# A change to a kernel

A Trainium2 kernel in raw Bass. Each change is traced through the code before it is run; then its result is given, and at the end why.

## The inputs

From the reference program:

~~~python
kernel_name = 'mk_gnn_ffn_d1_gnn_r16_3cc95a'
~~~

The reference program's inputs, by name, type and shape:

~~~text
x: float32 [625, 768]
src: int32 [10000]
dst: int32 [10000]
L0_gnn_W1: float32 [768, 768]
L0_gnn_b1: float32 [768]
L0_gnn_W2: float32 [768, 768]
L0_gnn_b2: float32 [768]
L0_ffn_ln1_g: float32 [768]
L0_ffn_ln1_b: float32 [768]
L0_ffn_ln2_g: float32 [768]
L0_ffn_ln2_b: float32 [768]
L0_ffn_Wq: float32 [12, 768, 64]
L0_ffn_Wk: float32 [12, 768, 64]
L0_ffn_Wv: float32 [12, 768, 64]
L0_ffn_Wp: float32 [768, 768]
L0_ffn_bp: float32 [768]
L0_ffn_Wg: float32 [768, 8]
L0_ffn_W1: float32 [8, 768, 3072]
L0_ffn_b1: float32 [8, 3072]
L0_ffn_W2: float32 [8, 3072, 768]
L0_ffn_b2: float32 [8, 768]
~~~

## The kernel

This version passes the check below. Parts that the changes do not touch are left out, as marked.

~~~python
from contextlib import ExitStack
import concourse.bass as bass
from concourse import mybir
F32 = mybir.dt.float32
F32R = mybir.dt.float32r
BF16 = mybir.dt.bfloat16
F16 = mybir.dt.float16
I32 = mybir.dt.int32
U32 = mybir.dt.uint32
ALU = mybir.AluOpType
ACT = mybir.ActivationFunctionType
AX = mybir.AxisListType.X
N, D = 625, 768
NE = 10000
H, HS = 12, 64
E, DF = 8, 3072
EPS = 1e-5
P = 125
C = N // P
HALF = 314
NP = 2 * HALF
DC = D // 128
HB = D // 2
PAIRS = H // 2
BIG = 4096
DECODE_BUSY, DEG_BUSY = 40, 10
EC = NE // P
EU = 4
GROUPS = [8, 8, EC // EU - 16]
RADIX = 4096
CAP = 128
K_OVER = N // CAP
TILES = E + K_OVER
CH = 3 * D
FCH = DF // (CH // DC)
FW = CH // DC
JW = FW // 128
SCH = 2 * FCH
AHEAD = 3
SLOTS = 4
RAWS = 4
GNN1, GNN2, WV, WQ, WK, WP = range(6)
FRONT = 12
PAIR_FRONT = {(0, 1): 8, (0, 3): 9, (1, 1): 10}
F_SLOTS, F_RAWS = 3, 2
F_SLOT = (0, 1, 2, 0, 1, 2, 0, 3, 1, 2, 0, 1)
E_SLOT = 2
def pairs(hi_lo_a, hi_lo_b):
    (ah, al), (bh, bl) = hi_lo_a, hi_lo_b
    return ((ah, bh), (ah, bl), (al, bh))
def build(nc, x, src, dst, gW1, gb1, gW2, gb2, ln1_g, ln1_b, ln2_g, ln2_b,
          Wq, Wk, Wv, Wp, bp, Wg, W1, b1, W2, b2, out):
    ctx = ExitStack()
    with ctx:
        def sb(name, shape, dt, stack=ctx):
            return stack.enter_context(nc.sbuf_tensor(name, shape, dt))
        def sem(name):
            return ctx.enter_context(nc.semaphore(name))
        def region(name, size, *variants):
            made = {}
            for variant in variants:
                with ExitStack() as s:
                    for n, shape, dt in variant:
                        made[n] = sb(n, shape, dt, s)
            sb(name, [128, size], F32)
            return made
        x1_d = nc.dram_tensor("x1_d", (N, D), F32, kind="Internal").ap()
        xf_d = nc.dram_tensor("xf_d", (N, D), F32, kind="Internal").ap()
        hs_d = nc.dram_tensor("hs_d", ((TILES + 1) * CAP, D), F32, kind="Internal").ap()
        ys_d = nc.dram_tensor("ys_d", ((TILES + 1) * CAP, D), F32, kind="Internal").ap()
# ... lines 71 to 73 left out
        before = sb("before", [P, P], BF16)
# ... lines 75 to 108 left out
        RB = 7680
# ... lines 110 to 143 left out
        S, ohs, ohd = R0["S"], R0["ohs"], R0["ohd"]
# ... lines 145 to 154 left out
        Sd = (R2["Sh"], R2["Sl"])
        k_ = (R2["kh"], R2["kl"])
        x2, base = R2["x2"], R2["base"]
        xs, tmp, b1r = R3["xs"], R3["tmp"], R3["b1r"]
# ... lines 159 to 163 left out
        ps = ctx.enter_context(nc.psum_tensor("ps", [128, 8, 512], F32))
        def two(b, rows_=128):
            return ps[0:rows_, b:b + 2, 0:HALF]
        def wide(b, rows_):
            return ps[0:rows_, b:b + 2, 0:HB]
        def halves(t):
            return t.rearrange("p (a b) -> p a b", a=2)
        def blocks(b, rows_, n, width=128):
            flat = ps[0:rows_, b:b + 2, :].rearrange("p a b -> p (a b)")
            return flat[:, 0:n * 128].rearrange("p (n w) -> p n w", w=128)[:, :, 0:width]
        def turned_parts(u):
            c, nb = u % C, min(u % C + 1, 4)
            parts = [(blocks(4 + u % 2, P, nb, P), 0, nb)]
            if c == 4:
                parts.append((ps[0:P, 6:7, 384:384 + P], 4, 1))
            return parts
        def score_banks(u):
            h, c = divmod(u, C)
            return (c + 2 * (h % 2)) % 4
        def score_rows(u):
            b = score_banks(u)
            if u % C < 4:
                return ps[0:P, b, :]
            return ps[0:P, b:b + 2, :].rearrange("p a b -> p (a b)")
        UNITS = H * C
# ... lines 189 to 196 left out
        s_var, s_root = sem("variances_made"), sem("roots_made")
        s_vec, s_act = sem("vector_steps"), sem("scalar_steps")
        s_ef, s_oh, s_ohused = sem("edge_columns"), sem("onehots_made"), sem("onehots_used")
        s_cint, s_cdec, s_cadd = sem("counts_read"), sem("counts_decoded"), sem("counts_added")
# ... lines 201 to 210 left out
        s_tr, s_trh, s_trl, s_pv, s_pvh, s_pvl = (sem(n) for n in (
            "probs_turned", "probs_hi", "probs_lo", "heads_done", "heads_hi", "heads_lo"))
        s_ptz = sem("probs_padded")
        s_wp, s_x2, s_base, s_n2, s_n2T, s_h2T, s_gate = (sem(n) for n in (
            "attn_projected", "x2_made", "base_made", "n2_made", "n2_turned", "h2T_made", "gates_done"))
# ... lines 216 to 232 left out
        def wview(t):
            return t[:, :].rearrange("p (c f) -> p c f", c=3)
        class Count:
            def __init__(self, eng, s):
                self.eng, self.s, self.n = eng, s, 0
            def __call__(self, ins):
                self.n += 1
                ins.then_inc(self.s, 1)
                self.eng.wait_ge(self.s, self.n)
        def split(n):
            return (s_flo0, n) if n <= F_SLOTS else (s_flo, n - F_SLOTS)
        USED = {GNN1: (s_xw, C), GNN2: (s_xw, 2 * C), WV: (s_pj, C), WQ: (s_pj, C + PAIRS),
                WK: (s_pj, C + 2 * PAIRS), WP: (s_wp, C)}
        def slot_free(n):
            earlier = [m for m in range(n) if F_SLOT[m] == F_SLOT[n]]
            return USED[earlier[-1] // 2] if earlier else (s_agg, 2 * DC) if n >= F_SLOTS else None
        def raw_value(n):
            total = 0
            for m in range(n % F_RAWS, n + 1, F_RAWS):
                total += 48 if m // 2 in (WQ, WK, WV) else 16
            return total
        FULL = [raw_value(FRONT - 2), raw_value(FRONT - 1), 0, 0]
        block = ctx.enter_context(nc.Block())
        @block.sync
        def _(sp):
# ... lines 258 to 267 left out
            for n in range(FRONT):
# ... lines 269 to 272 left out
                if m in (WQ, WK, WV):
                    for c in range(3):
                        sp.dma_start(wview(r)[:, c, :].rearrange("p (h s) -> p h s", h=H),
                                     head(mats[m])[3 * half + c]).then_inc(s_raw[n % F_RAWS], 16)
                else:
                    sp.dma_start(wview(r), mat(mats[m])[:, 3 * half:3 * half + 3, :]
# ... lines 279 to 308 left out
        def _(g):
            step = Count(g, s_pool)
            gp = nc.gpsimd
            gp.iota(iota16[:, :], pattern=[[1, 626]], base=0, channel_multiplier=0,
                    allow_small_or_imprecise_dtypes=True).then_inc(s_const, 1)
            step(gp.memset(ident[:, :], 0.0))
            gp.affine_select(out=ident[:, :], in_=ident[:, :], compare_op=ALU.not_equal, fill=1.0,
# ... lines 316 to 331 left out
            gp.iota(iota8[:, :], pattern=[[1, E]], base=0, channel_multiplier=0,
                    allow_small_or_imprecise_dtypes=True).then_inc(s_const, 1)
            gp.iota(capk[:, :], pattern=[[CAP, K_OVER]], base=CAP, channel_multiplier=0,
                    allow_small_or_imprecise_dtypes=True).then_inc(s_const, 1)
            def add_counts(gr):
                g.wait_ge(s_cdec, gr + 1)
                gp.tensor_tensor(S[:, :, 0:HALF], S[:, :, 0:HALF], clo[:, :, :], ALU.add)
                gp.tensor_tensor(S[:, :, HALF:NP], S[:, :, HALF:NP], chi[:, :, :], ALU.add).then_inc(s_cadd, 1)
# ... lines 340 to 359 left out
            g.dma_start(tok(xf_d), xf[:, :, :]).then_inc(s_xfst, 16)
            g.wait_ge(s_sc, UNITS)
            g.wait_ge(s_xfst, 16)
            g.wait_ge(s_x1st, 16)
# ... lines 364 to 372 left out
            for c in range(C):
                g.indirect_dma_start(out=hs_d[:, :], out_offset=bass.IndirectOffsetOnAxis(ap=slot[:, c:c + 1], axis=0),
                                     in_=n2[:, c, :], in_offset=None).then_inc(s_scat, 16)
            g.wait_ge(s_scat, 16 * C)
            g.dma_start(hs[0:CAP, :], hs_d[0:CAP, :]).then_inc(s_hs, 16)
            g.wait_ge(s_base, C)
            for c in range(C):
                g.indirect_dma_start(out=x2[:, c, :], out_offset=None, in_=b2[:, :],
                                     in_offset=bass.IndirectOffsetOnAxis(ap=eidx[:, c:c + 1], axis=0)
                                     ).then_inc(s_b2g, 16)
            def tile(t):
                g.wait_ge(s_hgT, t + 1)
                g.dma_start(hs[0:CAP, :], hs_d[bass.ds((t + 1) * CAP, CAP), :]).then_inc(s_hs, 16)
                g.wait_ge(s_yev, 2 * t + 2)
                g.dma_start(ys_d[bass.ds(t * CAP, CAP), :], ysb[0:CAP, :]).then_inc(s_yst, 16)
# ... lines 388 to 398 left out
            for c in range(C):
                g.indirect_dma_start(out=x2[:, c, :], out_offset=None, in_=ys_d[:, :],
                                     in_offset=bass.IndirectOffsetOnAxis(ap=slot1[:, c:c + 1], axis=0)
                                     ).then_inc(s_yg, 16)
            g.wait_ge(s_yg, 16 * C)
        @block.scalar
        def _(a):
            act = nc.scalar
            def hi(out_, in_, s, func=ACT.Copy):
                act.activation(out_, in_, func).then_inc(s, 1)
            roots = [0]
            def root_of(n=1):
                roots[0] += 1
                a.wait_ge(s_var, roots[0])
                act.activation(root[:, 0:n], var[:, 0:n], ACT.Sqrt).then_inc(s_root, 1)
            def front(n):
                if n >= F_SLOTS:
                    a.wait_ge(*slot_free(n))
                a.wait_ge(s_raw[n % F_RAWS], raw_value(n))
                hi(front_w[F_SLOT[n]][0][:, :], raw[n % F_RAWS][:, :], s_fhi)
# ... lines 419 to 423 left out
            for g in range(len(GROUPS)):
# ... lines 425 to 428 left out
                if g == 0:
                    front(0)
                    a.wait_ge(s_misc, 1)
                    act.activation(lnT[:, :], ps[:, 6, 0:4 * DC], ACT.Copy).then_inc(s_miscev, 1)
                    act.activation(b1T[:, :], ps[:, 6, 128:320], ACT.Copy).then_inc(s_miscev, 1)
                if g == 1:
                    front(1)
            for c in range(C):
                a.wait_ge(s_S, C)
                act.activation(Sd[0][:, c, :], S[:, c, :], ACT.Copy).then_inc(s_Shi, 1)
            root_of(C)
            root_of(C)
            for c in range(C):
                a.wait_ge(s_ln0, c + 1)
                hi(xn[0][:, c, :], tmp[:, c % 2, :], s_xnh)
            front(2)
            def agg(r):
                for m in range(DC):
                    a.wait_ge(s_agg, r * DC + m + 1)
                    if not r and not m:
                        a.wait_ge(s_Slo, C)
                        a.wait_ge(s_zero, 16 * (TILES + 1 + K_OVER))
                    hi(halves(ag[0][:, m, :]), two(2 * (m % 2)), s_aggh)
            agg(0)
            for c in range(C):
                a.wait_ge(s_t, c + 1)
                hi(xn[0][:, c, :], tmp[:, c % 2, :], s_hh)
            front(3)
            front(4)
            agg(1)
            def h_turned(c):
                a.wait_ge(s_n1T, c + 1)
                if c >= 2:
                    a.wait_ge(s_hTl, c - 1)
                for m in range(DC):
                    act.activation(aff[c % 2][:, m, :], blocks(2 * (c % 2), 128, DC, P)[:, m, :], ACT.Identity,
                                   scale=lnT[:, m:m + 1], bias=lnT[:, DC + m:DC + m + 1]).then_inc(s_aff, 1)
                a.wait_ge(s_aff, DC * (c + 1))
                hi(hT[0][:, :, c * P:(c + 1) * P], aff[c % 2][:, :, :], s_hTh)
            def v_out(c):
                a.wait_ge(s_pj, c + 1)
                if not c:
                    a.wait_ge(s_x1st, 16)
                hi(v[0][:, c, :].rearrange("p (a b) -> p a b", a=2), wide(4 + 2 * (c % 2), P), s_pjh)
            for i in range(C + 1):
                root_of(2)
                if i >= 3:
                    h_turned(i - 3)
                if i == 4:
                    front(5)
            h_turned(3)
            v_out(0)
            h_turned(4)
            v_out(1)
            front(6)
            v_out(2)
            front(7)
            v_out(3)
            v_out(4)
            def pair_out(r, m):
                a.wait_ge(s_pj, C + r * PAIRS + m + 1)
                if not r and not m:
                    a.wait_ge(s_xfst, 16)
                hi(halves((q, k_)[r][0][:, m, :]), two(2 * (m % 2)), s_pjh)
            for r in range(2):
                for m in range(PAIRS):
                    pair_out(r, m)
                    if (r, m) in PAIR_FRONT:
                        front(PAIR_FRONT[r, m])
            front(11)
            def split_hi(n, t):
                if isinstance(t, int) and n < SLOTS:
                    a.wait_ge(*USED[WK if n == 0 else WP])
                else:
                    a.wait_ge(s_used, SCH * t + n + 1 - SLOTS)
                a.wait_ge(s_raw[n % RAWS], (SCH // RAWS * 16) * t + FULL[n % RAWS] + 16 * (n // RAWS + 1))
                hi(whi[n % SLOTS][:, :], raw[n % RAWS][:, :], s_mhi)
            def turned(u):
                h, c = divmod(u, C)
                a.wait_ge(s_tr, u + 1)
                if u == 0:
                    a.wait_ge(s_ptz, 1)
                elif c == 0 and h or c == 2 and h:
                    a.wait_ge(s_pv, 2 * h - 1 + c // 2)
                for place, b0, nb in turned_parts(u):
                    ins = act.activation(pT[0][:, b0:b0 + nb, c * P:(c + 1) * P], place, ACT.Copy)
                ins.then_inc(s_trh, 1)
            def head_out(h):
                r0 = 64 * (h % 2)
                a.wait_ge(s_pv, 2 * h + 2)
                hi(halves(q[0][r0:r0 + 64, h // 2, :]), ps[r0:r0 + 64, 6:8, 0:HALF], s_pvh)
            for i in range(UNITS + 5):
                if 3 <= i < UNITS + 3:
                    turned(i - 3)
                if i < UNITS:
                    c = i % C
                    n = (c + 1) * P + (c + 1) % 2
# ... lines 526 to 528 left out
                    act.activation(pr[:, i % 3, 0:n], score_rows(i)[:, 0:n], ACT.Exp, bias=negmax[:, i % 2, :],
                                   scale=float(D) ** -0.5, accum_out=ssum[:, i % 2, :]).then_inc(s_ex, 1)
                if i >= 9 and (i - 9) % C == 0:
                    head_out((i - 9) // C)
            split_hi(0, 0)
            def h2_turned(c):
                a.wait_ge(s_n2T, c + 1)
                for m in range(DC):
                    act.activation(h2T[:, m, c * P:(c + 1) * P], blocks(0, 128, DC, P)[:, m, :], ACT.Identity,
                                   scale=lnT[:, 2 * DC + m:2 * DC + m + 1],
                                   bias=lnT[:, 3 * DC + m:3 * DC + m + 1]).then_inc(s_h2T, 1)
            for c in range(C):
                if c == C - 1:
                    split_hi(1, 0)
                root_of()
                if c >= 1:
                    h2_turned(c - 1)
# ... lines 546 to 549 left out
            def tile_in(n_in, n_a):
                a.wait_ge(s_hgT, n_in)
                for m in range(DC):
                    act.activation(hgf[:, m, :], blocks(6, 128, DC, CAP)[:, m, :], ACT.Identity,
                                   scale=lnT[:, 2 * DC + m:2 * DC + m + 1],
                                   bias=lnT[:, 3 * DC + m:3 * DC + m + 1]).then_inc(s_hga, 1)
                a.wait_ge(s_hga, n_a)
                hi(hg[0][:, :, :], hgf[:, :, :], s_hgh)
            tile_in(1, DC)
            def tile(t, first):
                for k in range(SCH):
                    if k == 0:
                        for n in range(3 if first else 0, 3):
                            split_hi(n, t)
                        if not first:
                            a.wait_ge(s_used, SCH * t)
                            a.wait_ge(s_yst, 16 * t)
# ... lines 567 to 578 left out
                    if k == FCH + 2:
                        tile_in(t + 2, DC * t + 2 * DC)
            tile(0, True)
            with a.Fori(1, E) as t:
                tile(t, False)
# ... lines 584 to 592 left out
        def _(d):
            dve = nc.vector
            step = Count(d, s_vec)
            def lo(out_, in_, hi_, s, relu=False):
                if relu:
                    dve.scalar_tensor_tensor(out_, in_, 0.0, hi_, ALU.max, ALU.subtract).then_inc(s, 1)
                else:
                    dve.tensor_tensor(out_, in_, hi_, ALU.subtract).then_inc(s, 1)
            def front(n):
                d.wait_ge(s_fhi, n + 1)
                w_hi, w_lo = front_w[F_SLOT[n]]
                lo(w_lo[:, :], raw[n % F_RAWS][:, :], w_hi[:, :], s_flo)
            def rsqrt(in_, by, op, out_, n):
                rsqrts[0] += 1
                dve.tensor_scalar(var[:, 0:n], in_, by, None, op).then_inc(s_var, 1)
                d.wait_ge(s_root, rsqrts[0])
                step(dve.reciprocal(root[:, 0:n], root[:, 0:n]))
                step(dve.tensor_tensor(newt[:, 0:n], root[:, 0:n], root[:, 0:n], ALU.mult))
                step(dve.tensor_tensor(newt[:, 0:n], newt[:, 0:n], var[:, 0:n], ALU.mult))
                step(dve.tensor_scalar(newt[:, 0:n], newt[:, 0:n], -0.5, 1.5, ALU.mult, ALU.add))
                step(dve.tensor_tensor(out_, newt[:, 0:n], root[:, 0:n], ALU.mult))
            rsqrts = [0]
            def norm(out_, in_):
                dve.bn_stats(stats[:, 0, 0, :], in_[:, 0:HB])
                step(dve.bn_stats(stats[:, 0, 1, :], in_[:, HB:D]))
                step(dve.bn_aggr(mv[:, :], stats[:, 0, :, :]))
                rsqrt(mv[:, 1:2], EPS, ALU.add, rstd[:, :], 1)
                return dve.tensor_scalar(out_, in_, mv[:, 0:1], rstd[:, :], ALU.subtract, ALU.mult)
# ... lines 621 to 624 left out
            step(dve.tensor_copy(ef[:, 0:2, :], ei[:, :, :]))
            step(dve.tensor_scalar(ef[:, 2, :], ef[:, 1, :], float(HALF), None, ALU.is_ge))
            step(dve.scalar_tensor_tensor(ef[:, 3, :], ef[:, 2, :], -float(HALF), ef[:, 1, :], ALU.mult, ALU.add))
            step(dve.tensor_scalar(ef[:, 2, :], ef[:, 2, :], float(RADIX - 1), 1.0, ALU.mult, ALU.add))
            def onehots(i, first):
                for j in range(EU):
                    at = bass.ds(i * EU + j, 1)
                    if not first:
                        d.wait_ge(s_ohused, EU * i + j - (EU - 1))
                    dve.tensor_scalar(ohs[:, j, :], iota16[:, :], ef[:, 0, at], None, ALU.is_equal)
                    dve.tensor_scalar(ohd[:, j, :], iota16[:, 0:HALF], ef[:, 3, at], ef[:, 2, at],
                                      ALU.is_equal, ALU.mult).then_inc(s_oh, 1)
            def decode(g):
                d.wait_ge(s_cint, g + 1)
                if g:
                    d.wait_ge(s_cadd, g)
                dve.tensor_scalar(clo[:, :, :], cint[:, :, :], RADIX - 1, None, ALU.bitwise_and)
                dve.tensor_scalar(chi[:, :, :], cint[:, :, :], 12, None, ALU.logical_shift_right).then_inc(s_cdec, 1)
            d.wait_ge(s_const, 9)
            dve.tensor_copy(onesr[:, :], onesb[:, 0:2]).then_inc(s_busy, 1)
            at = 0
            for g, steps in enumerate(GROUPS):
                if g == 0:
                    onehots(0, True)
                    with d.Fori(1, steps) as i:
                        onehots(i, False)
                else:
                    with d.Fori(at, at + steps) as i:
                        onehots(i, False)
# ... lines 654 to 674 left out
            deg = ps[0:P, 5, 0:2 * C].rearrange("p (c o) -> p c o", o=2)[:, :, 0]
            dve.tensor_scalar(dtmp[:, 0, :], deg, 0.0, None, ALU.is_gt)
            rsqrt(deg, 1.0, ALU.max, dtmp[:, 1, :], C)
            step(dve.tensor_tensor(dinv[:, :], dtmp[:, 0, :], dtmp[:, 1, :], ALU.mult))
            dve.tensor_tensor(rx[:, 1, :], rx[:, 0, :], dinv[:, :], ALU.mult).then_inc(s_dinv, 1)
            step(dve.reduce_max(mv[:, 0:1], deg, AX))
            dve.tensor_scalar(big[:, 0:1], mv[:, 0:1], float(BIG), None, ALU.is_ge).then_inc(s_big, 1)
            d.wait_ge(s_dinv, 1)
            for c in range(C + 1):
# ... lines 684 to 694 left out
            def agg(r):
                for m in range(DC):
                    d.wait_ge(s_aggh, r * DC + m + 1)
                    lo(halves(ag[1][:, m, :]), two(2 * (m % 2)), halves(ag[0][:, m, :]), s_aggl)
            agg(0)
            d.wait_ge(s_bc, 32)
            for c in range(C):
# ... lines 702 to 707 left out
                d.wait_ge(s_tb, c + 1)
                dve.tensor_scalar(tmp[:, c % 2, :], tmp[:, c % 2, :], 0.0, dinv[:, c:c + 1], ALU.max, ALU.mult
                                  ).then_inc(s_t, 1)
                d.wait_ge(s_hh, c + 1)
                lo(xn[1][:, c, :], tmp[:, c % 2, :], xn[0][:, c, :], s_hl)
            front(3)
            front(4)
            agg(1)
            d.wait_ge(s_xb, C)
            def h_turned(c):
                rows_ = slice(c * P, (c + 1) * P)
                d.wait_ge(s_hTh, c + 1)
                lo(hT[1][:, :, rows_], aff[c % 2][:, :, :], hT[0][:, :, rows_], s_hTl)
            def v_out(c):
                d.wait_ge(s_pjh, c + 1)
                lo(v[1][:, c, :].rearrange("p (a b) -> p a b", a=2), wide(4 + 2 * (c % 2), P),
                   v[0][:, c, :].rearrange("p (a b) -> p a b", a=2), s_pjl)
            for i in range(C + 1):
                if i < C:
                    d.wait_ge(s_xw, C + i + 1)
                    dve.scalar_tensor_tensor(xs[:, i, :].rearrange("p (a b) -> p a b", a=2), wide(4 + 2 * (i % 2), P),
                                             dinv[:, i:i + 1], xs[:, i, :].rearrange("p (a b) -> p a b", a=2),
                                             ALU.mult, ALU.add).then_inc(s_x1, 1)
                norms = [(1, xf[:, i - 1, :], n1[:, i - 1, :], s_n1)] if i else []
                norms += [(0, xs[:, i, :], xf[:, i, :], s_xf)] if i < C else []
                for k, in_, _, _ in norms:
                    if k == 0:
                        d.wait_ge(s_x1, i + 1)
                    elif i:
                        d.wait_ge(s_xf, i)
                    for half in range(2):
                        ins = dve.bn_stats(stats[:, k, half, :], in_[:, half * HB:(half + 1) * HB])
                step(ins)
                for k, _, _, _ in norms:
                    ins = dve.bn_aggr(mvx[:, k, :], stats[:, k, :, :])
                step(ins)
                k0, k1 = min(n[0] for n in norms), max(n[0] for n in norms) + 1
                rsqrt(mvx[:, k0:k1, 1], EPS, ALU.add, rx[:, 0, k0:k1], k1 - k0)
                d.wait_ge(s_vec, step.n)
                for k, in_, out_, s_ in norms:
                    dve.tensor_scalar(out_, in_, mvx[:, k, 0:1], rx[:, 0, k:k + 1], ALU.subtract, ALU.mult
                                      ).then_inc(s_, 1)
                if i >= 3:
                    h_turned(i - 3)
                if i == 4:
                    front(5)
            h_turned(3)
            v_out(0)
            h_turned(4)
            for i in range(2):
                dve.memset(hT[i][:, :, N:NP].bitcast(F32), 0.0).then_inc(s_pad, 1)
            v_out(1)
            front(6)
            v_out(2)
            front(7)
            v_out(3)
            v_out(4)
            def pair_out(r, m):
                d.wait_ge(s_pjh, C + r * PAIRS + m + 1)
                lo(halves((q, k_)[r][1][:, m, :]), two(2 * (m % 2)), halves((q, k_)[r][0][:, m, :]), s_pjl)
            for r in range(2):
                for m in range(PAIRS):
                    pair_out(r, m)
                    if (r, m) in PAIR_FRONT:
                        front(PAIR_FRONT[r, m])
            front(11)
            d.wait_ge(s_pj, 2 * PAIRS + C)
            for i in range(2):
                for b in range(1, C, 2):
                    dve.memset(pT[i][:, b, b * P - 1:b * P].bitcast(F32), 0.0)
                last = dve.memset(pT[i][:, :, N:NP].bitcast(F32), 0.0)
            last.then_inc(s_ptz, 1)
            def turned(u):
                c = u % C
                d.wait_ge(s_trh, u + 1)
                cols = slice(c * P, (c + 1) * P)
                for place, b0, nb in turned_parts(u):
                    ins = dve.tensor_tensor(pT[1][:, b0:b0 + nb, cols], place,
                                            pT[0][:, b0:b0 + nb, cols], ALU.subtract)
                ins.then_inc(s_trl, 1)
            def head_out(h):
                r0 = 64 * (h % 2)
                d.wait_ge(s_pvh, h + 1)
                lo(halves(q[1][r0:r0 + 64, h // 2, :]), ps[r0:r0 + 64, 6:8, 0:HALF],
                   halves(q[0][r0:r0 + 64, h // 2, :]), s_pvl)
            for i in range(UNITS + 5):
                if i < UNITS:
                    c = i % C
                    n = (c + 1) * P + (c + 1) % 2
                    d.wait_ge(s_sc, i + 1)
                    dve.reduce_max(smax[:, i % 2, :], score_rows(i)[:, 0:n], AX).then_inc(s_rmx, 1)
                if 1 <= i <= UNITS:
                    d.wait_ge(s_ex, i)
                    dve.reciprocal(rsum[:, i % 2, :], ssum[:, (i - 1) % 2, :]).then_inc(s_rs, 1)
                if i < UNITS:
                    d.wait_ge(s_rmx, i + 1)
                    dve.tensor_scalar(negmax[:, i % 2, :], smax[:, i % 2, :], -(float(D) ** -0.5), None,
                                      ALU.mult).then_inc(s_mx, 1)
                if 3 <= i < UNITS + 3:
                    turned(i - 3)
                if 1 <= i <= UNITS:
                    d.wait_ge(s_rs, i)
                    n = ((i - 1) % C + 1) * P
                    dve.tensor_scalar(pr[:, (i - 1) % 3, 0:n], pr[:, (i - 1) % 3, 0:n], rsum[:, i % 2, :], None,
                                      ALU.mult).then_inc(s_nm, 1)
                if i >= 9 and (i - 9) % C == 0:
                    head_out((i - 9) // C)
            d.wait_ge(s_pv, 2 * H)
            def split_lo(n, t):
                d.wait_ge(s_mhi, SCH * t + n + 1)
                lo(wlo[n % SLOTS][:, :], raw[n % RAWS][:, :], whi[n % SLOTS][:, :], s_mlo)
            d.wait_ge(s_xfld, 16)
            split_lo(0, 0)
            for c in range(C):
                d.wait_ge(s_wp, c + 1)
                dve.tensor_tensor(x2[:, c, :].rearrange("p (a b) -> p a b", a=2), wide(4 + 2 * (c % 2), P),
                                  x2[:, c, :].rearrange("p (a b) -> p a b", a=2), ALU.add).then_inc(s_x2, 1)
# ... lines 825 to 843 left out
            for c in range(C):
                last = dve.tensor_scalar(ohe[:, c, :], iota8[:, :], ef5[:, c:c + 1], None, ALU.is_equal)
            step(last)
            ohb = rt[:, 4, 0:C * E // 2].bitcast(BF16).rearrange("p (c e) -> p c e", e=E)
# ... lines 848 to 877 left out
            step(dve.reduce_sum(ovend, tp[:, :, :], AX))
            dve.tensor_scalar(sl, qt, 0.0, None, ALU.is_gt)
            step(dve.tensor_tensor(ovb, ovend, nov, ALU.subtract))
            step(dve.tensor_tensor(prod, ohe, ovb.rearrange("p (o e) -> p o e", o=1).broadcast_to((P, C, E)), ALU.mult))
# ... lines 882 to 888 left out
            dve.tensor_copy(slot[:, :], sl).then_inc(s_slot, 1)
            dve.tensor_scalar(slot1[:, :], sl, float(CAP), None, ALU.add)
            dve.tensor_copy(over[0:1, 0:1], ovend[0:1, E - 1:E])
            step(dve.tensor_tensor(ok, ovend[0:1, :].rearrange("p (o e) -> p o e", o=1).broadcast_to((1, K_OVER, E)),
                                   iota8[0:1, 0:K_OVER].rearrange("p (s o) -> p s o", o=1).broadcast_to((1, K_OVER, E)),
                                   ALU.is_le))
            step(dve.reduce_sum(rt[0:1, 6, 32:32 + K_OVER], ok, AX))
            step(dve.tensor_scalar(rt[0:1, 6, 32:32 + K_OVER], rt[0:1, 6, 32:32 + K_OVER], float(E - 1), None, ALU.min))
            dve.tensor_copy(over[0:1, 1:1 + K_OVER], rt[0:1, 6, 32:32 + K_OVER]).then_inc(s_route, 1)
            def tile_in(n_h):
                d.wait_ge(s_hgh, n_h)
                lo(hg[1][:, :, :], hgf[:, :, :], hg[0][:, :, :], s_hgl)
# ... lines 901 to 906 left out
            def tile(e, t, first):
                for k in range(SCH):
                    if k == 0:
                        for n in range(2 if first else 0, 2):
                            split_lo(n, t)
                        if not first:
                            d.wait_ge(s_used, SCH * t)
                            d.wait_ge(s_yst, 16 * t)
                        dve.tensor_copy(ysb[0:CAP, HB:D], ps[0:CAP, 5, 0:HB]).then_inc(s_yev, 1)
                    if 2 <= k <= FCH + 1:
                        d.wait_ge(s_hidT, FCH * t + k - 1)
                        bcol = b1T[:, bass.ds(e * (DF // 128) + JW * (k - 2), JW)]
                        dve.tensor_tensor(bia[:, k % 2, :, :], blocks(2 + k % 2, 128, JW, CAP),
                                          bcol.rearrange("p (j o) -> p j o", o=1).broadcast_to((128, JW, CAP)),
                                          ALU.add).then_inc(s_bia, 1)
                    if k + 2 < SCH and not (first and k == 0):
                        split_lo(k + 2, t)
                    if 2 <= k <= FCH + 1:
                        d.wait_ge(s_hTh2, FCH * t + k - 1)
                        lo(hTT[1][:, JW * (k - 2):JW * (k - 1), :], bia[:, k % 2, :, :],
                           hTT[0][:, JW * (k - 2):JW * (k - 1), :], s_hTl2, relu=True)
                    if k == FCH + 2:
                        tile_in(t + 2)
            tile(0, 0, True)
            with d.Fori(1, E) as t:
                tile(t, t, False)
# ... lines 933 to 941 left out
            for c in range(C):
                d.wait_ge(s_yg, 16 * C)
                dve.scalar_tensor_tensor(x2[:, c, :], x2[:, c, :], wtok[:, c:c + 1], base[:, c, :],
                                         ALU.mult, ALU.add).then_inc(s_fin, 1)
        @block.tensor
        def _(pe):
            mm = nc.tensor.matmul
            def wpart(n, c):
                return [wview(t)[:, c % 3, :] for t in front_w[F_SLOT[n + c // 3]]]
            def count(i, first, last):
                for j in range(EU):
                    pe.wait_ge(s_oh, EU * i + j + 1)
                    for m in range(C):
                        ins = mm(ps[0:P, m, 0:HALF], ohs[:, j, m * P:(m + 1) * P], ohd[:, j, :],
                                 start=first and j == 0, stop=last and j == EU - 1)
                    ins.then_inc(s_ohused, 1)
            at = 0
            for g, steps in enumerate(GROUPS):
                if g:
                    pe.wait_ge(s_cint, g)
                count(at, True, False)
                with pe.Fori(at + 1, at + steps - 1) as i:
                    count(i, False, False)
                count(at + steps - 1, False, True)
                at += steps
                if g == 0:
                    pe.wait_ge(s_const, 9)
                    pe.wait_ge(s_rows, 64)
                    pe.wait_ge(s_b1r, 32)
                    nc.tensor.transpose(ps[:, 6, 0:4 * DC], rows[:, :], ident[0:4 * DC, 0:4 * DC])
                    for i in range(2):
                        ins = nc.tensor.transpose(ps[:, 6, 128 + 96 * i:224 + 96 * i], b1r[:, i, :], ident[0:96, 0:96])
                    ins.then_inc(s_misc, 1)
            def keep_busy(n, left, right):
                for _ in range(n):
                    mm(ps[0:left.shape[-1], 7, 0:512], left, right, start=True, stop=True)
            keep_busy(DECODE_BUSY, onesb[:, :], ohs[:, 0, 0:512])
            pe.wait_ge(s_busy, 1)
            pe.wait_ge(s_Shi, C)
            pe.wait_ge(s_Slo, C)
            for c2 in range(C):
                for c in range(C):
                    for i, t in enumerate(Sd):
                        ins = mm(ps[0:P, 5, 2 * c2:2 * c2 + 2], t[:, c, c2 * P:(c2 + 1) * P], onesr[:, :],
                                 start=c == 0 and i == 0, stop=c == C - 1 and i == 1)
            ins.then_inc(s_deg, 1)
            keep_busy(DEG_BUSY, onesb[:, :], ohs[:, 0, 0:512])
            pe.wait_ge(s_big, 1)
            mm(ps[0:1, 4, 0:2], big[:, 0:1], onesb[:, 0:2], start=True, stop=True).then_inc(s_bigs, 1)
            keep_busy(DEG_BUSY, onesb[:, :], ohs[:, 0, 0:512])
            pe.wait_ge(s_bigi, 1)
            any_big = pe.value_load(bigi[0:1, 0:1], min_val=0, max_val=P)
            def aggregate(r, exact):
                for m in range(DC):
                    if r or m >= 2:
                        pe.wait_ge(s_aggl, r * DC + m - 1)
                    for half in range(2):
                        for c in range(C):
                            if not r and not m and not half:
                                pe.wait_ge(s_xnl, c + 1)
                            xp = [t[:, c, m * 128:(m + 1) * 128] for t in xn]
                            sp_ = [t[:, c, half * HALF:(half + 1) * HALF] for t in Sd]
                            products = pairs(sp_, xp)[0:2 if exact else 3]
                            for i, (rr, l) in enumerate(products):
                                ins = mm(ps[:, 2 * (m % 2) + half, 0:HALF], l, rr, start=c == 0 and i == 0,
                                         stop=c == C - 1 and i == len(products) - 1)
                    ins.then_inc(s_agg, 1)
            def aggregation(r):
                with pe.If(any_big > 0):
                    aggregate(r, False)
                with pe.If(any_big < 1):
                    aggregate(r, True)
            def rows_product(lhs, n, c, bank):
                for half in range(2):
                    for m in range(DC):
                        lp = [t[:, m, c * P:(c + 1) * P] for t in lhs]
                        wp = [t[:, half * HB:(half + 1) * HB] for t in wpart(n, m)]
                        for i, (l, rr) in enumerate(pairs(lp, wp)):
                            ins = mm(ps[0:P, bank + half, 0:HB], l, rr,
                                     start=m == 0 and i == 0, stop=m == DC - 1 and i == 2)
                return ins
            pe.wait_ge(s_miscev, 2)
            aggregation(0)
            pe.wait_ge(s_aggl, DC)
            pe.wait_ge(*split(2))
            for c in range(C):
                if c >= 2:
                    pe.wait_ge(s_t, c - 1)
                ins = rows_product(ag, 2 * GNN1, c, 4 + 2 * (c % 2))
                ins.then_inc(s_xw, 1)
            pe.wait_ge(s_hl, C)
            aggregation(1)
            pe.wait_ge(s_aggl, 2 * DC)
            pe.wait_ge(*split(4))
            def turn_n1(c):
                pe.wait_ge(s_n1, c + 1)
                if c >= 2:
                    pe.wait_ge(s_aff, DC * (c - 1))
                for m in range(DC):
                    ins = nc.tensor.transpose(blocks(2 * (c % 2), 128, DC, P)[:, m, :], n1[:, c, m * 128:(m + 1) * 128],
                                              ident[0:P, 0:P])
                ins.then_inc(s_n1T, 1)
            for c in range(C):
                pe.wait_ge(s_x1, c - 1) if c >= 2 else pe.wait_ge(s_t, C)
                rows_product(ag, 2 * GNN2, c, 4 + 2 * (c % 2)).then_inc(s_xw, 1)
                if c >= 2:
                    turn_n1(c - 2)
            pe.wait_ge(s_x1, C)
            pe.wait_ge(*split(2 * WV + 2))
            for c in range(C):
                pe.wait_ge(s_hTl, c + 1)
                if c >= 2:
                    pe.wait_ge(s_pjl, c - 1)
                rows_product(hT, 2 * WV, c, 4 + 2 * (c % 2)).then_inc(s_pj, 1)
                if c < 2:
                    turn_n1(c + 3)
            pe.wait_ge(s_pad, 2)
            for r, w in enumerate((WQ, WK)):
                pe.wait_ge(*split(2 * w + 2))
                for m in range(PAIRS):
                    if r or m >= 2:
                        pe.wait_ge(s_pjl, C + r * PAIRS + m - 1)
                    for half in range(2):
                        for c in range(DC):
                            wp = [t[:, m * 128:(m + 1) * 128] for t in wpart(2 * w, c)]
                            hp = [t[:, c, half * HALF:(half + 1) * HALF] for t in hT]
                            for i, (l, rr) in enumerate(pairs(wp, hp)):
                                ins = mm(ps[:, 2 * (m % 2) + half, 0:HALF], l, rr,
                                         start=c == 0 and i == 0, stop=c == DC - 1 and i == 2)
                    ins.then_inc(s_pj, 1)
            pe.wait_ge(s_pjl, 2 * PAIRS + C)
            def scores(u):
# ... lines 1074 to 1079 left out
                for a0, a1 in ((0, min(n, 512)), (512, n)):
                    if a1 <= a0:
                        continue
                    bank = b + a0 // 512
                    qp = [t[r0:r0 + 64, m, c * P:(c + 1) * P] for t in q]
                    kp = [t[r0:r0 + 64, m, a0:a1] for t in k_]
                    d0, d1 = max(c * P, a0), min(n, a1)
                    for i, (l, rr) in enumerate(pairs(qp, kp)):
                        ins = mm(ps[0:P, bank, 0:a1 - a0], l, rr, start=i == 0, stop=i == 2)
                        if i == 0 and d1 > d0:
                            mm(ps[0:P, bank, d0 - a0:d1 - a0], identb[0:P, 0:P], cmask[:, d0 - c * P:d1 - c * P],
                               start=False, stop=False)
                ins.then_inc(s_sc, 1)
            def turn(u):
                pe.wait_ge(s_nm, u + 1)
                if u >= 2:
                    pe.wait_ge(s_trl, u - 1)
                for place, b0, nb in turned_parts(u):
                    for b in range(nb):
                        ins = nc.tensor.transpose(place[:, b, :],
                                                  pr[:, u % 3, (b0 + b) * P:(b0 + b + 1) * P], ident[0:P, 0:P])
                ins.then_inc(s_tr, 1)
            def values(h, half):
                m = h // 2
                pe.wait_ge(s_trl, C * h + (C if half else 3))
                if h:
                    pe.wait_ge(s_pvl, h)
                parts = []
                for b in range(C):
                    t0 = max(b * P - b % 2, half * HALF)
                    t1 = (half + 1) * HALF
                    if t0 < t1:
                        vp = [t[:, b, m * 128:(m + 1) * 128] for t in v]
                        pp = [t[:, b, t0:t1] for t in pT]
                        parts += [(t0, l, rr) for l, rr in pairs(vp, pp)]
                parts = parts[0:2] + parts[3:] + parts[2:3]
                for i, (t0, l, rr) in enumerate(parts):
                    ins = mm(ps[:, 6 + half, t0 - half * HALF:HALF], l, rr, start=i == 0, stop=i == len(parts) - 1)
                ins.then_inc(s_pv, 1)
            scores(0)
            for i in range(UNITS + 4):
                if i + 1 < UNITS:
                    scores(i + 1)
                    if i < 4:
                        keep_busy(4, k_[0][:, 0, 0:128], k_[0][:, 0, 0:512])
                if i >= 6 and (i - 6) % C == 0:
                    values((i - 6) // C, 0)
                if 2 <= i < UNITS + 2:
                    turn(i - 2)
                if i >= 8 and (i - 8) % C == 0:
                    values((i - 8) // C, 1)
            pe.wait_ge(s_pvl, H)
            pe.wait_ge(*split(FRONT))
            def turn_n2(c):
                pe.wait_ge(s_n2, c + 1)
                if c:
                    pe.wait_ge(s_h2T, DC * c)
                for m in range(DC):
                    ins = nc.tensor.transpose(blocks(0, 128, DC, P)[:, m, :], n2[:, c, m * 128:(m + 1) * 128],
                                              ident[0:P, 0:P])
                ins.then_inc(s_n2T, 1)
            def gate_products(c):
                pe.wait_ge(s_h2T, DC * (c + 1))
                for m in range(DC):
                    ins = mm(ps[0:P, 2, c * E:(c + 1) * E], h2T[:, m, c * P:(c + 1) * P], wg[:, m, :],
                             start=m == 0, stop=m == DC - 1)
                return ins
            pe.wait_ge(s_wg, 16)
            for c in range(C):
                if c >= 2:
                    pe.wait_ge(s_x2, c - 1)
                rows_product(q, 2 * WP, c, 4 + 2 * (c % 2)).then_inc(s_wp, 1)
                if c >= 2:
                    gate_products(c - 2)
                if c >= 1:
                    turn_n2(c - 1)
            gate_products(C - 2)
            turn_n2(C - 1)
            gate_products(C - 1).then_inc(s_gate, 1)
            pe.wait_ge(s_oh8, 1)
            ohb = rt[:, 4, 0:C * E // 2].bitcast(BF16).rearrange("p (c e) -> p c e", e=E)
            for c in range(C):
                for b in range(c + 1):
                    mm(ps[0:P, 3, c * E:(c + 1) * E], before[:, :] if b == c else onesb[:, :], ohb[:, b, :],
                       start=b == 0, stop=b == c)
            for b in range(C):
                ins = mm(ps[0:P, 3, C * E:(C + 1) * E], onesb[:, :], ohb[:, b, :], start=b == 0, stop=b == C - 1)
            ins.then_inc(s_rank, 1)
            def tile_in(n_in, n_read):
                pe.wait_ge(s_hs, n_in)
                if n_read is not None:
                    pe.wait_ge(s_hgl, n_read)
                for m in range(DC):
                    ins = nc.tensor.transpose(blocks(6, 128, DC, CAP)[:, m, :], hs[0:CAP, m * 128:(m + 1) * 128],
                                              ident[0:CAP, 0:CAP])
                ins.then_inc(s_hgT, 1)
            pe.wait_ge(s_route, 1)
            tile_in(16, None)
            def tile(t):
                first = isinstance(t, int)
                pe.wait_ge(s_hgl, t + 1)
                def turn_hid(k):
                    pe.wait_ge(s_hidev, FCH * t + k + 1)
                    if not first or k >= 2:
                        pe.wait_ge(s_bia, FCH * t + k - 1)
                    for j in range(JW):
                        ins = nc.tensor.transpose(blocks(2 + k % 2, 128, JW, CAP)[:, j, :],
                                                  hid[0:CAP, k % 2, j * 128:(j + 1) * 128], ident[0:CAP, 0:CAP])
                    ins.then_inc(s_hidT, 1)
                for k in range(FCH):
                    pe.wait_ge(s_mlo, SCH * t + k + 1)
                    if not first or k >= 2:
                        pe.wait_ge(s_hidev, FCH * t + k - 1)
                    i = k % SLOTS
                    for m in range(DC):
                        wp = [w[i][:, m * FW:(m + 1) * FW] for w in (whi, wlo)]
                        lp = [g_[:, m, :] for g_ in hg]
                        for j, (l, rr) in enumerate(pairs(lp, wp)):
                            ins = mm(ps[0:CAP, k % 2, 0:FW], l, rr, start=m == 0 and j == 0, stop=m == DC - 1 and j == 2)
                    ins.then_inc(s_used, 1)
                    if k:
                        turn_hid(k - 1)
                pe.wait_ge(s_yev, 2 * t + 2)
                for k in range(FCH):
                    pe.wait_ge(s_mlo, SCH * t + FCH + k + 1)
                    pe.wait_ge(s_hTl2, FCH * t + k + 1)
                    i = (FCH + k) % SLOTS
                    for half in range(2):
                        for j in range(JW):
                            wp = [w_[:, j, half * HB:(half + 1) * HB] for w_ in (wview(whi[i]), wview(wlo[i]))]
                            lp = [h_[:, JW * k + j, :] for h_ in hTT]
                            for jj, (l, rr) in enumerate(pairs(lp, wp)):
                                ins = mm(ps[0:CAP, 4 + half, 0:HB], l, rr, start=k == 0 and j == 0 and jj == 0,
                                         stop=k == FCH - 1 and j == JW - 1 and jj == 2)
                    ins.then_inc(s_used, 1)
                    if k == 0:
# ... lines 1216 to 1225 left out
_INS = ["x", "src", "dst", "L0_gnn_W1", "L0_gnn_b1", "L0_gnn_W2", "L0_gnn_b2", "L0_ffn_ln1_g", "L0_ffn_ln1_b",
        "L0_ffn_ln2_g", "L0_ffn_ln2_b", "L0_ffn_Wq", "L0_ffn_Wk", "L0_ffn_Wv", "L0_ffn_Wp", "L0_ffn_bp",
        "L0_ffn_Wg", "L0_ffn_W1", "L0_ffn_b1", "L0_ffn_W2", "L0_ffn_b2"]
def kernel(**inputs):
# ... lines 1230 to 1235 left out
    for name in _INS:
        a = _np.ascontiguousarray(inputs[name])
        arrays[f"in_{name}"] = a
        args.append(nc.dram_tensor(f"in_{name}", a.shape, _mybir.dt.from_np(a.dtype), kind="ExternalInput").ap())
    out = nc.dram_tensor("out_x", (N, D), F32, kind="ExternalOutput").ap()
# ... lines 1241 to 1244 left out
~~~

## The check

Each version is built for the chip and then run in the instruction-level simulator with its race detector on. The run must end, and the outputs must be finite and agree with the reference within bounds. A version can fail by a data race, a semaphore race, a deadlock, NaN or inf, wrong values, a read of memory that it has not written, or a refusal by the build. The simulator fills memory that was never written with NaN and refuses most reads of bytes that still belong to an earlier tile.

## Change 1, to the kernel above

~~~diff
--- before.py
+++ after.py
@@ -23,7 +23,7 @@
 HB = D // 2
 PAIRS = H // 2
 BIG = 4096
-DECODE_BUSY, DEG_BUSY = 40, 10
+DECODE_BUSY, DEG_BUSY = 58, 10
 EC = NE // P
 EU = 4
 GROUPS = [8, 8, EC // EU - 16]
@@ -471,12 +471,11 @@
                     a.wait_ge(s_x1st, 16)
                 hi(v[0][:, c, :].rearrange("p (a b) -> p a b", a=2), wide(4 + 2 * (c % 2), P), s_pjh)
             for i in range(C + 1):
-                root_of(2)
-                if i >= 3:
-                    h_turned(i - 3)
                 if i == 4:
                     front(5)
-            h_turned(3)
+                root_of(2)
+                if i >= 2:
+                    h_turned(i - 2)
             v_out(0)
             h_turned(4)
             v_out(1)
@@ -738,19 +737,18 @@
                     for half in range(2):
                         ins = dve.bn_stats(stats[:, k, half, :], in_[:, half * HB:(half + 1) * HB])
                 step(ins)
+                if i == 4:
+                    front(5)
                 for k, _, _, _ in norms:
                     ins = dve.bn_aggr(mvx[:, k, :], stats[:, k, :, :])
                 step(ins)
                 k0, k1 = min(n[0] for n in norms), max(n[0] for n in norms) + 1
                 rsqrt(mvx[:, k0:k1, 1], EPS, ALU.add, rx[:, 0, k0:k1], k1 - k0)
-                d.wait_ge(s_vec, step.n)
                 for k, in_, out_, s_ in norms:
                     dve.tensor_scalar(out_, in_, mvx[:, k, 0:1], rx[:, 0, k:k + 1], ALU.subtract, ALU.mult
                                       ).then_inc(s_, 1)
                 if i >= 3:
                     h_turned(i - 3)
-                if i == 4:
-                    front(5)
             h_turned(3)
             v_out(0)
             h_turned(4)
@@ -972,9 +970,9 @@
                     for i in range(2):
                         ins = nc.tensor.transpose(ps[:, 6, 128 + 96 * i:224 + 96 * i], b1r[:, i, :], ident[0:96, 0:96])
                     ins.then_inc(s_misc, 1)
-            def keep_busy(n, left, right):
+            def keep_busy(n, left, right, bank=7):
                 for _ in range(n):
-                    mm(ps[0:left.shape[-1], 7, 0:512], left, right, start=True, stop=True)
+                    mm(ps[0:left.shape[-1], bank, 0:512], left, right, start=True, stop=True)
             keep_busy(DECODE_BUSY, onesb[:, :], ohs[:, 0, 0:512])
             pe.wait_ge(s_busy, 1)
             pe.wait_ge(s_Shi, C)
@@ -1011,9 +1009,11 @@
                     aggregate(r, False)
                 with pe.If(any_big < 1):
                     aggregate(r, True)
-            def rows_product(lhs, n, c, bank):
+            def rows_product(lhs, n, c, bank, last_ready=None):
                 for half in range(2):
                     for m in range(DC):
+                        if last_ready and not half and m == DC - 1:
+                            pe.wait_ge(*last_ready)
                         lp = [t[:, m, c * P:(c + 1) * P] for t in lhs]
                         wp = [t[:, half * HB:(half + 1) * HB] for t in wpart(n, m)]
                         for i, (l, rr) in enumerate(pairs(lp, wp)):
@@ -1124,11 +1124,14 @@
                         keep_busy(4, k_[0][:, 0, 0:128], k_[0][:, 0, 0:512])
                 if i >= 6 and (i - 6) % C == 0:
                     values((i - 6) // C, 0)
+                if i >= UNITS:
+                    keep_busy(3, k_[0][:, 0, 0:128], k_[0][:, 0, 0:512], 0)
                 if 2 <= i < UNITS + 2:
                     turn(i - 2)
                 if i >= 8 and (i - 8) % C == 0:
                     values((i - 8) // C, 1)
-            pe.wait_ge(s_pvl, H)
+            pe.wait_ge(s_pvl, H - 2)
+            pe.wait_ge(s_trl, UNITS)
             pe.wait_ge(*split(FRONT))
             def turn_n2(c):
                 pe.wait_ge(s_n2, c + 1)
@@ -1148,7 +1151,7 @@
             for c in range(C):
                 if c >= 2:
                     pe.wait_ge(s_x2, c - 1)
-                rows_product(q, 2 * WP, c, 4 + 2 * (c % 2)).then_inc(s_wp, 1)
+                rows_product(q, 2 * WP, c, 4 + 2 * (c % 2), None if c else (s_pvl, H)).then_inc(s_wp, 1)
                 if c >= 2:
                     gate_products(c - 2)
                 if c >= 1:
~~~

### Trace

1. The diff, in order.
 - `DECODE_BUSY` goes from 40 to 58: more dummy products in bank 7.
 - Scalar: `front(5)` moves ahead of `root_of(2)` at i = 4, and `h_turned(0..3)` run at i = 2..5. This touches `aff`, `hT[0]`, `s_aff`, `s_hTh`, `s_fhi`.
 - Vector: `front(5)` moves between `bn_stats` and `bn_aggr` at i = 4. `d.wait_ge(s_vec, step.n)` goes.
 - Tensor: `keep_busy` gains `bank`, and `rows_product` gains `last_ready`.
 - Score loop: for i >= UNITS, three dummy products read `k_[0][:, 0, 0:512]` and write bank 0.
 - `s_pvl` wait drops from H to H - 2, a wait `s_trl >= UNITS` appears, and the first WP product carries `(s_pvl, H)`.

2. `DECODE_BUSY` = 58. The operands `onesb` and `ohs[:, 0, 0:512]` and bank 7 are those of the 40 earlier calls, in the same place and with no new wait. The extra 18 calls run before the `s_busy` wait, and PE issues them in order. Nothing else in the printed lines uses bank 7 here, and `S` work does not touch `ohs`. Closed.

3. Can the earlier `h_turned` on scalar deadlock?
 - At i = 2, scalar serves root i = 2, then `h_turned(0)` waits `s_n1T >= 1`. PE reaches `turn_n1(0)` after its c = 2 product, which needs `s_x1 >= 1`, and it needs `s_n1 >= 1`, which vector gives at i = 1. Met.
 - At i = 3, `h_turned(1)` needs `turn_n1(1)`, so `s_n1 >= 2`, given by vector at i = 2. Met.
 - At i = 4, `h_turned(2)` needs `s_n1 >= 3` (vector i = 3), `s_aff >= 6` (scalar `h_turned(0)`), and `s_hTl >= 1`. Vector gives the last at its i = 3 after `s_hTh >= 1`, already raised. Met.
 - At i = 5, root i = 5 is served first. `h_turned(3)` then needs PE in the WV loop at c = 0: `s_x1 >= 5`, `s_flo >= 3`, `s_hTl >= 1`, `s_n1 >= 4`, `s_aff >= 12`. All come from earlier trips, and `s_hTl >= 2` comes from vector i = 4.

4. Does `front(5)` close a cycle?
 - `F_SLOT[5]` is 2, whose earlier user is n = 2, so `slot_free(5)` is `(s_xw, 10)`. The c = 4 GNN2 product needs only `s_x1 >= 3` and the preceding `turn_n1(1)`, neither of which waits on scalar i = 4.
 - Vector at i = 4 has already passed `s_xw >= 10`, then waits `s_fhi >= 6`, which scalar raises before its root. The two streams agree in order. The slot's readers are finished, so writing `front_w[2]` is ordered.
 - The raw DMA lines for `r` are partly left out; the raw buffer order n = 5, 7 is unchanged.

5. Does an earlier `h_turned(0)` overwrite live bytes? `aff[c % 2]` keeps its guard `s_hTl >= c - 1`. PSUM banks 0..3 keep `s_aff >= DC * (c - 1)`. The placement of `aff` and `hT` is in omitted lines, so aliasing with `ag` cannot be fully checked. Even the old position allowed the c = 4 product to be still reading `ag` while `h_turned(0)` wrote, but that alone does not settle the c = 3 reader. It stays a small residue.

6. Is the removed `s_vec` wait needed? The Trainium skill's VectorE page warns that a same-engine read after write of a per-partition scalar needs a semaphore. `rsqrt` ends in `step(dve.tensor_tensor(out_, ...))`, and `Count.__call__` increments and then waits for `self.n`. The removed wait repeated that same value. `rx` and `mvx` are complete when `tensor_scalar` reads them.

7. Early WP start. `s_pvl >= 10` means heads 0..9, that is `q[:, 0..4, :]`, are written in both parts. The c = 0 product reads m = 0..4, then waits `s_pvl >= 12` before m = 5 of half 0; half 1 comes later on the same queue. Heads 10 and 11 write only m = 5, so the bytes are disjoint.
 - Banks: c = 0 writes 4 and 5. `turned_parts` used 4 + u % 2, with both readers finished at `s_trl >= 60`, since vector waits `s_trh` first. Head output is read from 6 and 7, which the c = 1 product writes only after `s_pvl >= 12`. Closed.

8. Dummy products, PSUM side. They run at i = 60..63 into bank 0. Unit 59 is h = 11, c = 4, banks 2 and 3; unit 58 is bank 1; unit 57 is bank (2 + 2) % 4 = 0. Is its reader done? At i = 59, `turn(57)` waits `s_nm >= 58`, which vector raises only after `s_ex >= 58`, and that Exp follows its `reduce_max`. Bank 0 is free, and no later score writes it. Legal shape: 128 columns stationary, 512 moving, one bank.

9. Dummy products, SBUF side. Who may overwrite `k_[0]` at that time? `k_ = (R2["kh"], R2["kl"])` and `x2, base = R2["x2"], R2["base"]` come from one `region`, whose variants each open in their own `ExitStack`, release, and so reuse the same bytes.
 - Sizes: `x2` is 5 * 768 * 4 = 15,360 bytes per partition, and with `base` 30,720, exactly `RB = 7680` floats. If R2 has that size, the variant covers the whole region, so `kh` lies under one of them. R2's declaration is left out.
 - The writer: gpsimd does `g.wait_ge(s_sc, UNITS)`, then waits for the `xf_d` and `x1_d` stores, then runs lines 364 to 372, partly left out. Vector later does `d.wait_ge(s_xfld, 16)` and adds into `x2`, so the fill of `x2` from DRAM belongs there. `s_sc >= 60` marks the last old reader of `k_`.

10. Run the order. `scores(59)` is issued at i = 58 and raises `s_sc` to 60. At i = 59, PE does `turn(57)`. At i = 60, `keep_busy` reads `k_[0][:, 0, 0:512]`, then again at 61, 62 and 63, twelve products in all. Before i = 60, PE waits only on `s_nm`, `s_trl` and `s_pvl`, none raised by gpsimd. Gpsimd's refill waits only on `s_sc` = 60 and stores long finished. Does any semaphore raised by the dummy products hold the DMA? They carry no `then_inc`. Does PE wait `s_xfld` before them? No. The reload into R2 and the PE reads are therefore unordered, and the DMA is ready about two units before the first dummy product.

11. Weighing. The dummy results in bank 0 are discarded, so values would stay right, and no hang was found. The fault is an SBUF race: DMA write of the `x2` or `base` bytes against the tensor engine's read of `kh`. It is possible on every schedule because nothing orders the pair. The remaining doubt is the exact byte placement in R2 and the unseen reload lines, with the aliasing of step 5 behind it. The forecast is a data race in the tail of the score loop.

Verdict before the run: it fails with a data race (chance of passing: 10 in 100).

### Result

The version failed with a data race.

~~~text
RaceCondition: Single-core race (core 0)
READ(kh) without proper synchronization with prior op WRITE(x2) that updates xf_back to 16, but this READ only waited on xf_back >= 0. The prior op is SDMA packets on SWDGE queue 0 (qPoolDynamic) engines 10,11,12,13,14 (#5 on engine 0).
Prior Instruction I-500 :  PL DMACopy wait:S[x1_stored]>=16 out=[dt.float32@x2_set:[[3840, 125], [768, 5], [1, 768]]] in=[dt.float32@xf_d_set:[[768, 125], [96000, 5], [1, 768]]] queue=qPoolDynamic mode=Copy oob_is_err=True cce_op=AluOpType.bypass single_packet=False ant_dge_precooked=False  update:S[xf_back]+=16
Current Instruction I-6826 :  PE Matmult out=[dt.float32@ps_set:[[4096, 128], [1, 512]]] in=[dt.float32r@kh_set:[[3768, 128], [1, 512]], dt.float32r@kh_set:[[3768, 128], [1, 128]]] start_tensor_calc=True stop_tensor_calc=True tile_size=(128, 128) tile_position=(0, 0) 
~~~

## Trying a fix

Steps 9 and 10 found this fault: I-500 refills `x2` over `kh`, and I-6826 reads `kh` with `xf_back` waited only to 0. The tail products need an operand that stays live; `q[0][:, 0, :]` does until the WP products, without delaying the refill.

~~~diff
--- before.py
+++ after.py
@@ -1126,5 +1126,5 @@
                     values((i - 6) // C, 0)
                 if i >= UNITS:
-                    keep_busy(3, k_[0][:, 0, 0:128], k_[0][:, 0, 0:512], 0)
+                    keep_busy(3, q[0][:, 0, 0:128], q[0][:, 0, 0:512], 0)
                 if 2 <= i < UNITS + 2:
                     turn(i - 2)
~~~

Heads 0 and 1 wrote `q[0][:, 0, :]`, and the tensor queue has waited `s_pvl >= 10` in `values(10, 0)` before i = 60. Heads 10 and 11 write only block 5. The WP products still need block 0, so its reuse should come later. Count, shape and bank 0 stay as they were. The left-out placement of `q` and a second race hidden by the first remain risks, both smaller than the evidence for the repair. Chance of passing: 90 in 100.

The patched version passed the check.

The run confirms that reading `q[0]` in the tail leaves no race that the check reports; the patched version was not run on a chip. The patch cures the fault: all twelve products stay, with no wait added. Nothing of the change is given up. Gpsimd's `g.wait_ge(s_sc, UNITS)` is another place to mend, by waiting for a signal after the products, but that would hold back the reload. The placement of `q` stands in left-out lines.

## Why change 1 failed

The rule comes from the code: `s_sc` = `UNITS` declares the last read of `k_`, so a read issued after that count needs an order of its own before the reload. The older `keep_busy(4, k_[0]...)` sits at i < 4, ahead of the last score on PE's in-order queue, so the count covers it.

On a chip the products could read half-replaced bytes, but bank 0 is discarded and overwritten by the later transposes, and the read does not alter `x2`. By the code, the outputs would likely stay right. Not run.

The trace in hindsight. The forecast was right, and steps 9 and 10 decided it. Recounted: `x2` holds 3840 floats per partition, 15,360 bytes, and `kh` rows are 6 * 628 = 3768 elements.

Step 9 rested on the left-out `R2` declaration and the left-out reload lines; the message bears out both the reload and its conflict with `kh`. Step 5's doubt about `aff`, `hT` and `ag` rested on left-out placement. The patched version keeps that part of the change, and the check found nothing there; this settles nothing about a chip. Step 4's raw DMA lines also stayed unseen. Step 10's claim that PE waits only on `s_nm`, `s_trl` and `s_pvl` before i = 60 was not supported: the start of `scores` stands in left-out lines 1074 to 1079. What it needed, that no wait covers the reload, is borne out by the message's `xf_back >= 0`.

To carry over. When filler products are added after the last counted read of a buffer, check which semaphore count releases its bytes to another tensor of the same region, and whether the new read comes before that count is raised or is ordered before the overwrite in another way.
